# Compressed interaction network with MLP head over gathered embeddings

A Trainium2 kernel in raw Bass, and a series of changes to it. Each change is traced through the code, then its result is given.

The kernel gathers 32 embedding fields per sample, forms three interaction layers over 32 column pairs of 2 x 512, sums them over the embedding dimension and feeds three dense layers. Every engine walks the same 33 steps through `run_steps`, each of 32 slots on the tensor, vector and scalar engines: three peeled, a `Fori` of six trips with four steps each, then six peeled. In a step the vector engine makes layer 1 products of pair s and layer 2 products of pair s-1, and the tensor engine contracts them three slots later, while layer 0 of pair s+1 is prepared. The two PSUM halves of `wide` pass from tensor to scalar engine by numbered uses counted in `s_wide` and `s_took`, and `exch` passes by numbered events counted in `s_ev` and `s_taken`. The sync engine copies repeated field rows into `kept` through the DRAM scratch `x0_rows`, and the gpsimd engine gathers and sums the layer outputs.

## The inputs

The reference program's inputs, by name, type and shape:

~~~text
dense_ctx: float32 [2048, 16]
ids: int32 [2048, 32]
tbl_0: float32 [125000, 16]
tbl_1: float32 [12500, 16]
tbl_2: float32 [1000, 16]
tbl_3: float32 [1000, 16]
tbl_4: float32 [12500, 16]
tbl_5: float32 [1250, 16]
tbl_6: float32 [125000, 16]
tbl_7: float32 [12500, 16]
tbl_8: float32 [1000, 16]
tbl_9: float32 [1250, 16]
tbl_10: float32 [1250, 16]
tbl_11: float32 [1000, 16]
tbl_12: float32 [1250, 16]
tbl_13: float32 [1250, 16]
tbl_14: float32 [1250, 16]
tbl_15: float32 [125000, 16]
tbl_16: float32 [1000, 16]
tbl_17: float32 [125000, 16]
tbl_18: float32 [1250, 16]
tbl_19: float32 [12500, 16]
tbl_20: float32 [12500, 16]
tbl_21: float32 [1000, 16]
tbl_22: float32 [1000, 16]
tbl_23: float32 [12500, 16]
tbl_24: float32 [125000, 16]
tbl_25: float32 [12500, 16]
tbl_26: float32 [1250, 16]
tbl_27: float32 [1250, 16]
tbl_28: float32 [1000, 16]
tbl_29: float32 [125000, 16]
tbl_30: float32 [1000, 16]
tbl_31: float32 [12500, 16]
W_top1: float32 [208, 512]
b_top1: float32 [512]
W_top2: float32 [512, 256]
b_top2: float32 [256]
W_top3: float32 [256, 1]
L0_rec_W0: float32 [32, 32, 64]
L0_rec_W1: float32 [32, 64, 64]
L0_rec_W2: float32 [32, 64, 64]
~~~

## The kernel

This version passes the check below.

~~~python
from contextlib import ExitStack
import concourse.bass as bass
import numpy as np
from concourse import mybir
FP32 = mybir.dt.float32
F32R = mybir.dt.float32r
I32 = mybir.dt.int32
U32 = mybir.dt.uint32
ACT = mybir.ActivationFunctionType
ALU = mybir.AluOpType
AX = mybir.AxisListType
B, M, D, K = 2048, 32, 16, 64
NB = 128
BT = B // NB
BLK = 512
PAIRS = B * D // (2 * BLK)
H1, H2 = 512, 256
ND = 16
SHIFT_TILES = 5
NT = M * K // 128
DOUBLE = 8
SINGLE = NT - DOUBLE
PRODS = 4
BEHIND, AHEAD = 3, 4
REPEATED = list(range(6, NT, 3))
COPIED = [t for t in range(NT) if t not in REPEATED]
MLP = 3
STEP0, UNROLL, LOOPS = 3, 4, 6
FOLD = 128 * (SHIFT_TILES - 1) + M
LAST = PAIRS
LEAD = 4
SEQUENCE = {1: list(range(NT)), 2: list(range(DOUBLE, NT)) + list(range(DOUBLE))}
ORDER = ([(1, t) for t in SEQUENCE[1][:LEAD]]
         + [x for a, b in zip(SEQUENCE[2][:NT - LEAD], SEQUENCE[1][LEAD:]) for x in ((2, a), (1, b))]
         + [(2, t) for t in SEQUENCE[2][NT - LEAD:]])
SLOTS = len(ORDER)
ROWS_SLOT = {p - AHEAD: p for p, (layer, t) in enumerate(ORDER) if layer == 1 and t in REPEATED}
PREP_SLOT = 1
SQ_SLOT = {5: 0, 8: 1, 11: 2, 17: 3, 23: 4}
L0_SLOT = {8: 0, 12: 1, 16: 2, 21: 3, 26: 4}
SPLIT_HIGH_SLOT, SPLIT_LOW_SLOT = 22, 25
DENSE_SLOT = 20
MLP1_SLOT = {28: (0, 1), 29: (2, 3)}
MLP2_SLOT, MLP3_SLOT = 31, 4
X3_SLOT, X1_SLOT, X2_SLOT = 3, 27, 31
USES = len(REPEATED) + SHIFT_TILES + 1
USES_BEFORE = SHIFT_TILES + 1
def is_int(x):
    return isinstance(x, int)
def within(x, low, high):
    return not is_int(x) or low <= x <= high
class Step:
    def __init__(self, c, k):
        self.c, self.k = c, k
        self.s = UNROLL * c + (STEP0 + k)
        self.b = 2 * c + (STEP0 + k) // 2
        self.odd = (STEP0 + k) % 2
        evens = self.b + self.odd
        if is_int(self.s):
            self.event = 1 + 2 * max(self.b - 1, 0) + max(evens - 2, 0)
        else:
            self.event = 1 + 2 * (self.b - 1) + (evens - 2)
        self.use = USES * self.s + USES_BEFORE
        self.use_parity = (USES * (STEP0 + k) + USES_BEFORE) % 2
    def uses(self, slot):
        n = 0
        for t in range(slot + 1):
            found = []
            if t in ROWS_SLOT and self.unit(ROWS_SLOT[t]):
                found.append(("rows", self.unit(ROWS_SLOT[t])))
            if t in SQ_SLOT and within(self.s, 0, PAIRS - 2):
                found.append(("sums", SQ_SLOT[t]))
            if t == PREP_SLOT and within(self.s, 0, PAIRS - 2):
                found.append(("prep", None))
            n += len(found)
        n -= len(found)
        return [(kind, what, self.use + n + i, (self.use_parity + n + i) % 2)
                for i, (kind, what) in enumerate(found)]
    def use_of(self, kind, slot):
        return [index for k, _, index, _ in self.uses(slot) if k == kind][0]
    def of_parity(self, d):
        return self.c + ((STEP0 + self.k) // 2 + d) // 2 + 1
    def pair_parity(self, d):
        return (STEP0 + self.k + d) % 2
    def tile_parity(self, d=0):
        return ((STEP0 + self.k + d) // 2) % 2
    def at(self, d):
        if is_int(self.s):
            return peeled(self.s + d) if 0 <= self.s + d <= LAST else None
        return Step(self.c, self.k + d)
    def has(self, layer):
        return within(self.s, 0, PAIRS - 1) if layer == 1 else within(self.s, 1, LAST)
    def unit(self, pos):
        d, pos = pos // SLOTS, pos % SLOTS
        step = self.at(d) if d else self
        return Unit(step, pos) if step and step.has(ORDER[pos][0]) else None
class Unit:
    def __init__(self, step, pos):
        self.step, self.pos = step, pos
        self.layer, self.tile = ORDER[pos]
        d = 0 if self.layer == 1 else -1
        self.pair, self.pp, self.tp = step.s + d, step.pair_parity(d), step.tile_parity(d)
        self.first = self.tile == SEQUENCE[self.layer][0]
        self.last = self.tile == SEQUENCE[self.layer][-1]
        s = step.s
        before = sum(step.has(layer) for layer, _ in ORDER[:pos])
        self.index = (0 if is_int(s) and s == 0 else 2 * NT * s - NT) + before
        self.buf = before % PRODS
        self.place = self.tile - DOUBLE if self.tile >= DOUBLE else SINGLE + DOUBLE * self.pp + self.tile
def peeled(s):
    return Step((s - STEP0) // UNROLL, (s - STEP0) % UNROLL)
def run_steps(eng, one_step):
    for s in range(STEP0):
        one_step(None, peeled(s))
    with eng.Fori(0, LOOPS) as c:
        for k in range(UNROLL):
            one_step(c, Step(c, k))
    for s in range(STEP0 + UNROLL * LOOPS, LAST + 1):
        one_step(None, peeled(s))
def tower(nc, dense, ids, tables, w_top1, b_top1, w_top2, b_top2, w_top3, w0, w1, w2,
          sel_rows, sel_sums, sel_fold, identity, x0_rows, out):
    with ExitStack() as ctx:
        def sb(name, shape, dt=FP32):
            return ctx.enter_context(nc.sbuf_tensor(name, shape, dt))
        def pb(name, shape):
            return ctx.enter_context(nc.psum_tensor(name, shape, FP32))
        def sem(name):
            return ctx.enter_context(nc.semaphore(name))
        ident = sb("ident", [128, 128])
        ident_r = sb("ident_r", [128, 128], F32R)
        rows = sb("rows", [128, len(REPEATED) // 2, 128], F32R)
        sums = sb("sums", [64, SHIFT_TILES, 128], F32R)
        u = sb("u", [128, SHIFT_TILES, K])
        wk = {1: sb("w1s", [128, NT, K]), 2: sb("w2s", [128, NT, K])}
        wt_a = sb("wt_a", [128, H1])
        wt_b = sb("wt_b", [K + ND + 1, H1])
        wt2 = sb("wt2", [128, H1 // 128, H2])
        wt3 = sb("wt3", [128, H2 // 128])
        bt2 = sb("bt2", [128, H2 // 128])
        idx = [sb(f"idx{i}", [128, M], I32) for i in range(2)]
        emb = sb("emb", [128, M, D])
        parts = sb("parts", [128, D, 2, 2, M], F32R)
        x0 = [sb(f"x0_{i}", [128, 2 * BLK], F32R) for i in range(2)]
        sq = [sb(f"sq{i}", [128, 2, BLK]) for i in range(2)]
        xk = {l: [sb(f"x{l}_{i}", [128, 2, BLK]) for i in range(2)] for l in (1, 2)}
        x3 = [sb(f"x3_{i}", [128, BLK]) for i in range(2)]
        fields = sb("fields", [M, 2, BLK])
        prod = sb("prod", [128, PRODS, 2, BLK])
        kept = sb("kept", [128, SINGLE + 2 * DOUBLE, 2, BLK])
        mixed = sb("mixed", [128, B])
        dense_t = mixed[64:64 + ND + 1, :]
        y = mixed[96:97, :]
        z2 = sb("z2", [128, 2, BLK])
        z = {1: [mixed[0:64, i * BLK:(i + 1) * BLK] for i in range(2)], 2: [z2[:, i, :] for i in range(2)]}
        zh23 = sb("zh23", [128, 2, 2 * NB])
        zh = {1: mixed[0:64, 2 * BLK:2 * BLK + 2 * NB], 2: zh23[:, 0, :], 3: zh23[:, 1, :]}
        zr12, zr3, z3b = sb("zr12", [128, NB]), sb("zr3", [128, NB]), sb("z3b", [K, NB])
        z3_dense = sb("z3_dense", [K + ND + 1, NB])
        h1 = sb("h1", [128, H1 // 128, NB])
        h2 = sb("h2", [128, H2 // 128, NB])
        def stage(place, p, shape):
            n = int(np.prod(shape))
            flat = kept[0:p, place:place + -(-n // (2 * BLK)), :, :].rearrange("p s h n -> p (s h n)")[:, 0:n]
            return flat.rearrange("p (a b) -> p a b", b=shape[1])
        rows_raw = stage(0, 128, (len(REPEATED) // 2, 128))
        sums_raw = stage(1, 64, (SHIFT_TILES, 128))
        w0_in = stage(2, 128, (M * M // 128, K))
        dense_in = stage(3, 128, (BT, ND + 1))
        fold = stage(4, 128, (M * M // 128, FOLD))
        wide = pb("wide", [128, 2, 2, BLK])
        acc = [pb(f"acc{l}", [128, BLK]) for l in range(3)]
        exch = pb("exch", [128, BLK])
        WTOP_DMAS = 6
        s_ids = [sem(f"ids_loaded{i}") for i in range(2)]
        s_const = sem("consts_loaded")
        s_w0 = sem("w0_loaded")
        s_w12 = sem("w12_loaded")
        s_wtop = sem("wtop_loaded")
        s_gather = sem("gathered")
        s_go = sem("gather_may_start")
        s_sel = sem("selectors_ready")
        s_ones = sem("ones_ready")
        s_dtr = sem("dense_transposed")
        s_dt = sem("dense_t_ready")
        s_high = sem("high_ready")
        s_low = sem("low_ready")
        s_ev = sem("event_ready")
        s_taken = sem("event_taken")
        s_l0 = sem("l0_tile_done")
        s_wide = sem("wide_ready")
        s_took = sem("wide_taken")
        s_copied = {t: sem(f"rows_copied{t}") for t in COPIED}
        s_stored = sem("fields_stored")
        s_carry = sem("fields_seen")
        s_prod = sem("prod_ready")
        s_unit = sem("unit_done")
        s_x = {1: sem("x1_ready"), 2: sem("x2_ready"), 3: sem("x3_ready")}
        s_zm = {1: sem("z1_second"), 2: sem("z2_second")}
        s_z = {1: sem("z1_summed"), 2: sem("z2_summed"), 3: sem("z3_summed")}
        s_half = sem("z_halved")
        s_zr = sem("z_reduced")
        s_z3b = sem("z3_moved")
        s_z3 = sem("z3_joined")
        s_dense = sem("dense_picked")
        s_y = sem("y_ready")
        s_out = sem("out_stored")
        block = ctx.enter_context(nc.Block())
        @block.sync
        def _(sp):
            def load_ids(b, par):
                sp.dma_start(idx[par][:, :], ids[bass.ds(b * NB, NB), :]).then_inc(s_ids[par], 16)
            load_ids(0, 0)
            load_ids(1, 1)
            sp.dma_start(dense_in[:, :, 0:ND], dense.rearrange("(t p) f -> p t f", p=NB)).then_inc(s_const, 16)
            sp.dma_start(ident[:, :], identity).then_inc(s_const, 16)
            sp.dma_start(sums_raw[:, :, :], sel_sums).then_inc(s_const, 16)
            sp.dma_start(rows_raw[:, :, :], sel_rows).then_inc(s_const, 16)
            for l, w in ((1, w1), (2, w2)):
                for mi in range(2):
                    sp.dma_start(wk[l][64 * mi:64 * mi + 64, :, :],
                                 w.rearrange("(i two) h k -> two h i k", two=2)[mi]).then_inc(s_w12, 16)
            sp.dma_start(wt_a[:, :], w_top1[0:2 * K, :]).then_inc(s_wtop, 16)
            sp.dma_start(wt_b[0:K + ND, :], w_top1[2 * K:3 * K + ND, :]).then_inc(s_wtop, 16)
            sp.dma_start(wt_b[K + ND:K + ND + 1, :], b_top1.rearrange("(a n) -> a n", a=1)).then_inc(s_wtop, 16)
            sp.dma_start(wt2[:, :, :], w_top2.rearrange("(k p) n -> p k n", p=128)).then_inc(s_wtop, 16)
            sp.dma_start(wt3[:, :], w_top3.rearrange("(k p) n -> p (k n)", p=128),
                         allow_slow_non_contiguous=True).then_inc(s_wtop, 16)
            sp.dma_start(bt2[:, :], b_top2.rearrange("(k p) -> p k", p=128),
                         allow_slow_non_contiguous=True).then_inc(s_wtop, 16)
            def copy_rows(pair, pp, reader, t):
                if reader:
                    sp.wait_ge(s_prod, reader.index + 1)
                place = t - DOUBLE if t >= DOUBLE else SINGLE + DOUBLE * pp + t
                for r in range(2):
                    sp.dma_start(kept[64 * r:64 * r + 64, place, :, :],
                                 x0_rows[pp, 2 * t + r:2 * t + r + 1, :, :].to_broadcast([64, 2, BLK]))\
                        .then_inc(s_copied[t], 16)
            def store_fields(pair, pp, index):
                sp.wait_ge(s_took, index + 1)
                sp.dma_start(x0_rows[pp], fields[:, :, :]).then_inc(s_stored, 16)
            def await_fields(pair):
                sp.wait_ge(s_stored, 16 * (pair + 1))
                sp.sem_inc(s_carry, 1)
            store_fields(0, 0, 1)
            await_fields(0)
            for t in COPIED:
                if t < DOUBLE:
                    copy_rows(0, 0, None, t)
            def one_step(c, st):
                s, b = st.s, st.b
                if not st.odd:
                    if within(b, 2, BT):
                        sp.wait_ge(s_y, b - 1)
                        store(b - 2)
                    if within(b, 0, BT - 3):
                        sp.wait_ge(s_gather, 16 * M * (b + 1))
                        load_ids(b + 2, st.tile_parity())
                for t in COPIED:
                    if t >= DOUBLE and within(s, 0, PAIRS - 1):
                        copy_rows(s, st.pair_parity(0), st.unit(ORDER.index((2, t))), t)
                    if t == DOUBLE and within(s, 0, PAIRS - 2):
                        store_fields(s + 1, st.pair_parity(1), st.use_of("sums", min(SQ_SLOT)))
                if within(s, 0, PAIRS - 2):
                    await_fields(s + 1)
                    for t in COPIED:
                        if t < DOUBLE:
                            copy_rows(s + 1, st.pair_parity(1), st.unit(ORDER.index((2, t))), t)
            def store(b):
                sp.dma_start(out.rearrange("b one -> one b")[:, bass.ds(b * NB, NB)], y[:, bass.ds(b * NB, NB)])\
                    .then_inc(s_out, 16)
            run_steps(sp, one_step)
            sp.wait_ge(s_y, BT)
            store(BT - 1)
            sp.wait_ge(s_out, 16 * BT)
        @block.gpsimd
        def _(pool):
            def gather(b, par, nth, lo, hi):
                if lo == 0:
                    pool.wait_ge(s_ids[par], 16 * nth)
                    if not is_int(b) or b > 0:
                        pool.wait_ge(s_low, b)
                        pool.wait_ge(s_high, b)
                pool.sem_inc(s_go, 1)
                for m in range(lo, hi):
                    pool.indirect_dma_start(
                        emb[:, m, :], None, tables[m],
                        bass.IndirectOffsetOnAxis(ap=idx[par][:, m:m + 1].bitcast(U32), axis=0)
                    ).then_inc(s_gather, 16)
            def z_of_layer(l, pair, pp, tp, b):
                p = 64 * l
                a_half, b_half = xk[l][pp][0:p, 0, :], xk[l][pp][0:p, 1, :]
                pool.wait_ge(s_x[l], pair + 1)
                if pp == 0:
                    if not is_int(b) or b >= 2:
                        pool.wait_ge(s_half, 3 * (b - 1))
                    pool.tensor_tensor(z[l][tp], a_half, b_half, ALU.add).then_inc(s_z[l], 1)
                else:
                    pool.wait_ge(s_z[l], pair)
                    pool.tensor_tensor(z[l][tp], z[l][tp], a_half, ALU.add).then_inc(s_zm[l], 1)
                    pool.wait_ge(s_zm[l], b + 1)
                    pool.tensor_tensor(z[l][tp], z[l][tp], b_half, ALU.add).then_inc(s_z[l], 1)
            def z_reduce(b, tp):
                pool.wait_ge(s_z[1], 2 * b + 2)
                pool.wait_ge(s_z[2], 2 * b + 2)
                for l in (1, 2):
                    pool.tensor_tensor(zh[l], z[l][tp][:, 0:2 * NB], z[l][tp][:, 2 * NB:4 * NB], ALU.add)\
                        .then_inc(s_half, 1)
                pool.wait_ge(s_half, 3 * b + 2)
                pool.tensor_tensor(zr12[:, :], zh[2][:, 0:NB], zh[2][:, NB:2 * NB], ALU.add).then_inc(s_zr, 1)
                pool.wait_ge(s_zr, 3 * b + 1)
                pool.tensor_tensor(zr12[0:64, :], zh[1][:, 0:NB], zh[1][:, NB:2 * NB], ALU.add).then_inc(s_zr, 1)
                pool.wait_ge(s_x[3], 2 * b + 2)
                pool.tensor_tensor(x3[0][:, :], x3[0][:, :], x3[1][:, :], ALU.add).then_inc(s_z[3], 1)
                pool.wait_ge(s_z[3], b + 1)
                pool.tensor_tensor(zh[3], x3[0][:, 0:2 * NB], x3[0][:, 2 * NB:4 * NB], ALU.add).then_inc(s_half, 1)
                pool.wait_ge(s_half, 3 * b + 3)
                pool.tensor_tensor(zr3[:, :], zh[3][:, 0:NB], zh[3][:, NB:2 * NB], ALU.add).then_inc(s_zr, 1)
                pool.wait_ge(s_zr, 3 * b + 3)
            def join_z3(b):
                pool.wait_ge(s_z3b, b + 1)
                pool.tensor_tensor(z3_dense[0:K, :], zr3[0:K, :], z3b[:, :], ALU.add).then_inc(s_z3, 1)
            pool.memset(dense_in[:, :, ND:ND + 1], 1.0).then_inc(s_ones, 1)
            gather(0, 0, 1, 0, M)
            gather(1, 1, 1, 0, M // 2)
            z_of_layer(1, 0, 0, 0, 0)
            def one_step(c, st):
                s, b = st.s, st.b
                if st.odd:
                    if within(b, 1, BT):
                        z_reduce(b - 1, st.tile_parity(-2))
                    if within(b, 0, BT - 3):
                        gather(b + 2, st.tile_parity(), st.of_parity(2), 0, M // 2)
                    if within(b, 1, BT):
                        join_z3(b - 1)
                else:
                    if within(b, 0, BT - 2):
                        gather(b + 1, st.tile_parity(2), None, M // 2, M)
                    if within(b, 2, BT):
                        pool.wait_ge(s_y, b - 1)
                if within(s, 0, PAIRS - 2):
                    z_of_layer(1, s + 1, st.pair_parity(1), st.tile_parity(1), b + st.odd)
                if within(s, 0, PAIRS - 1):
                    z_of_layer(2, s, st.pair_parity(0), st.tile_parity(), b)
            run_steps(pool, one_step)
            pool.wait_ge(s_y, BT - 1)
            z_reduce(BT - 1, (BT - 1) % 2)
            join_z3(BT - 1)
        @block.scalar
        def _(act):
            act.dma_start(w0_in[:, :, :], w0.rearrange("m h k -> (m h) k").rearrange("(a p) k -> p a k", p=128))\
                .then_inc(s_w0, 16)
            act.dma_start(fold[:, :, :], sel_fold).then_inc(s_w0, 16)
            def split_high(b):
                act.wait_ge(s_gather, 16 * M * (b + 1))
                nc.scalar.copy(parts[:, :, :, 0, :],
                               emb[:, :, :].rearrange("p m d -> p d m").unsqueeze(2)
                               .to_broadcast([128, D, 2, M])).then_inc(s_high, 1)
            def take_x0(index, buf, pp):
                act.wait_ge(s_wide, index + 1)
                nc.scalar.copy(x0[pp][:, :], wide[:, buf, :, :].rearrange("p h n -> p (h n)")).then_inc(s_took, 1)
            def square(index, buf, t, pair):
                p = 128 if t < SHIFT_TILES - 1 else M
                if t >= 2:
                    act.wait_ge(s_l0, SHIFT_TILES * pair + t - 1)
                elif not is_int(pair) or pair > 0:
                    act.wait_ge(s_l0, SHIFT_TILES * pair - t)
                act.wait_ge(s_wide, index + 1)
                if t == 0:
                    if not is_int(pair) or pair > 0:
                        act.wait_ge(s_stored, 16 * pair)
                    nc.scalar.copy(fields[:, :, :], wide[0:M, buf, :, :])
                nc.scalar.activation(sq[t % 2][0:p, :, :], wide[0:p, buf, :, :], ACT.Square).then_inc(s_took, 1)
            def evacuate(layer, st, d):
                nxt, pair, pp = layer + 1, st.s + d, st.pair_parity(d)
                if layer == 0:
                    act.wait_ge(s_l0, SHIFT_TILES * (pair + 1))
                else:
                    last = (st if layer == 1 else st.at(-1)).unit(ORDER.index((layer, SEQUENCE[layer][-1])))
                    act.wait_ge(s_unit, last.index + 1)
                if nxt == 3:
                    if pp == 0 and not (is_int(pair) and pair < 2):
                        act.wait_ge(s_half, 3 * (st.b - 1))
                    nc.scalar.activation(x3[pp][:, :], acc[2][:, :], ACT.Relu).then_inc(s_x[3], 1)
                    return
                if not is_int(pair) or pair >= 2:
                    user = st.at(-1).unit(ORDER.index((nxt, SEQUENCE[nxt][-1])))
                    act.wait_ge(s_prod, user.index + 1)
                    act.wait_ge(s_z[nxt], pair - 1)
                for half in range(2):
                    for copy in range(2):
                        last = nc.scalar.activation(xk[nxt][pp][64 * copy:64 * copy + 64, half, :],
                                                    acc[layer][64 * half:64 * half + 64, :], ACT.Relu)
                last.then_inc(s_x[nxt], 1)
            def keep_rows(index, buf, q):
                step = q.step if q.tile >= DOUBLE else q.step.at(-1)
                reader = step and step.unit(ORDER.index((2, q.tile)))
                if reader:
                    act.wait_ge(s_prod, reader.index + 1)
                act.wait_ge(s_wide, index + 1)
                nc.scalar.copy(kept[:, q.place, :, :], wide[:, buf, :, :]).then_inc(s_took, 1)
            def mlp_inputs(b):
                nc.scalar.copy(z3_dense[K:K + ND + 1, :], dense_t[:, bass.ds(b * NB, NB)]).then_inc(s_dense, 1)
                act.wait_ge(s_zr, 3 * b + 3)
                nc.scalar.copy(z3b[:, :], zr3[K:2 * K, :]).then_inc(s_z3b, 1)
            def mlp_event(e, n, b):
                act.wait_ge(s_ev, e + 1)
                if n == 0:
                    nc.scalar.activation(h1[:, :, :], exch[:, :].rearrange("p (m b) -> p m b", b=NB),
                                         ACT.Relu).then_inc(s_taken, 1)
                elif n == 1:
                    for j in range(H2 // 128):
                        last = nc.scalar.activation(h2[:, j, :], exch[:, j * NB:(j + 1) * NB], ACT.Relu,
                                                    bias=bt2[:, j:j + 1])
                    last.then_inc(s_taken, 1)
                else:
                    nc.scalar.copy(y[:, bass.ds(b * NB, NB)], exch[0:1, 0:NB]).then_inc(s_taken, 1)
                    act.wait_ge(s_taken, e + 1)
                    act.sem_inc(s_y, 1)
            act.wait_ge(s_ev, 1)
            nc.scalar.copy(u[:, 0:SHIFT_TILES - 1, :],
                           exch[:, 0:(SHIFT_TILES - 1) * K].rearrange("p (t k) -> p t k", k=K))
            nc.scalar.copy(u[0:M, SHIFT_TILES - 1, :],
                           exch[0:M, (SHIFT_TILES - 1) * K:SHIFT_TILES * K]).then_inc(s_taken, 1)
            split_high(0)
            take_x0(0, 0, 0)
            for t in range(SHIFT_TILES):
                square(1 + t, (1 + t) % 2, t, 0)
            evacuate(0, peeled(0), 0)
            act.wait_ge(s_wtop, 16 * WTOP_DMAS)
            def one_step(c, st):
                s, b, e = st.s, st.b, st.event
                for slot in range(SLOTS):
                    for kind, what, index, buf in st.uses(slot):
                        if kind == "rows":
                            keep_rows(index, buf, what)
                        elif kind == "sums":
                            square(index, buf, what, s + 1)
                        else:
                            take_x0(index, buf, st.pair_parity(1))
                    if slot == SPLIT_HIGH_SLOT and not st.odd and within(b, 0, BT - 2):
                        split_high(b + 1)
                    if st.odd and within(b, 1, BT):
                        if slot == DENSE_SLOT:
                            mlp_inputs(b - 1)
                        if slot in (max(MLP1_SLOT), MLP2_SLOT):
                            mlp_event(e, int(slot == MLP2_SLOT), b - 1)
                            e = e + 1
                    if not st.odd and slot == MLP3_SLOT and within(b, 2, BT):
                        mlp_event(e, 2, b - 2)
                        e = e + 1
                    if slot == X3_SLOT and within(s, 2, LAST):
                        evacuate(2, st, -2)
                    if slot == X1_SLOT and within(s, 0, PAIRS - 2):
                        evacuate(0, st, 1)
                    if slot == X2_SLOT and within(s, 0, PAIRS - 1):
                        evacuate(1, st, 0)
            run_steps(act, one_step)
            act.wait_ge(s_unit, 2 * NT * PAIRS)
            nc.scalar.activation(x3[1][:, :], acc[2][:, :], ACT.Relu).then_inc(s_x[3], 1)
            mlp_inputs(BT - 1)
            e = peeled(LAST).event + 1
            for n in range(MLP):
                mlp_event(e + n, n, BT - 1)
        @block.vector
        def _(dve):
            dve.wait_ge(s_const, 16 * 4)
            nc.vector.tensor_copy(sums[:, :, :], sums_raw[:, :, :]).then_inc(s_sel, 1)
            nc.vector.tensor_copy(rows[:, :, :], rows_raw[:, :, :]).then_inc(s_sel, 1)
            nc.vector.tensor_copy(ident_r[:, :], ident[:, :]).then_inc(s_sel, 1)
            dve.wait_ge(s_dtr, 1)
            nc.vector.tensor_copy(dense_t, wide[0:ND + 1, :, :, :].rearrange("p a b c -> p (a b c)"))\
                .then_inc(s_dt, 1)
            def split_low(b):
                dve.wait_ge(s_high, b + 1)
                nc.vector.tensor_tensor(parts[:, :, :, 1, :],
                                        emb[:, :, :].rearrange("p m d -> p d m").unsqueeze(2)
                                        .to_broadcast([128, D, 2, M]),
                                        parts[:, :, :, 0, :].bitcast(FP32), ALU.subtract).then_inc(s_low, 1)
            split_low(0)
            def products(q):
                if q.first:
                    dve.wait_ge(s_x[q.layer], q.pair + 1)
                if q.layer == 1 and q.tile in COPIED:
                    dve.wait_ge(s_copied[q.tile], 32 * (q.pair + 1))
                elif q.layer == 1:
                    dve.wait_ge(s_took, q.step.use_of("rows", q.pos - AHEAD) + 1)
                if not is_int(q.index) or q.index >= PRODS:
                    dve.wait_ge(s_unit, q.index - PRODS + 1)
                nc.vector.tensor_tensor(prod[:, q.buf, :, :], kept[:, q.place, :, :],
                                        xk[q.layer][q.pp][:, :, :], ALU.mult).then_inc(s_prod, 1)
            def one_step(c, st):
                for slot in range(SLOTS):
                    if slot == SPLIT_LOW_SLOT and not st.odd and within(st.b, 0, BT - 2):
                        split_low(st.b + 1)
                    q = st.unit(slot)
                    if q:
                        products(q)
            run_steps(dve, one_step)
        @block.tensor
        def _(pe):
            mm = nc.tensor.matmul
            def exchange(e):
                pe.wait_ge(s_taken, e)
            def buffer(index):
                if not is_int(index) or index >= 2:
                    pe.wait_ge(s_took, index - 1)
            def transpose(index, buf, pp, b):
                buffer(index)
                if pp == 0:
                    pe.wait_ge(s_low, b + 1)
                for i in range(D // 2):
                    last = mm(wide[:, buf, i // 4, i % 4 * NB:(i % 4 + 1) * NB],
                              parts[:, D // 2 * pp + i, :, :, :].rearrange("p a b m -> p (a b m)"), ident_r[:, :],
                              start=True, stop=True)
                last.then_inc(s_wide, 1)
            def sum_fields(index, buf, t, pp):
                buffer(index)
                for half in range(2):
                    last = mm(wide[:, buf, half, :], sums[:, t, :], x0[pp][0:64, half * BLK:(half + 1) * BLK],
                              start=True, stop=True)
                last.then_inc(s_wide, 1)
            def l0_tile(index, t, pair):
                p = 128 if t < SHIFT_TILES - 1 else M
                pe.wait_ge(s_took, index + 1)
                if t == 0 and not (is_int(pair) and pair == 0):
                    pe.wait_ge(s_x[1], pair)
                for half in range(2):
                    last = mm(acc[0][64 * half:64 * half + 64, :], u[0:p, t, :], sq[t % 2][0:p, half, :],
                              start=t == 0, stop=t == SHIFT_TILES - 1)
                last.then_inc(s_l0, 1)
            def repeat_rows(index, buf, q):
                buffer(index)
                n = REPEATED.index(q.tile)
                p = 64 * (n % 2)
                for half in range(2):
                    last = mm(wide[:, buf, half, :], rows[p:p + 64, n // 2, :],
                              x0[q.pp][p:p + 64, half * BLK:(half + 1) * BLK], start=True, stop=True)
                last.then_inc(s_wide, 1)
            def contract(q):
                pe.wait_ge(s_prod, q.index + 1)
                if q.first and not (is_int(q.pair) and q.pair == 0):
                    pe.wait_ge(s_x[q.layer + 1], q.pair)
                for half in range(2):
                    last = mm(acc[q.layer][64 * half:64 * half + 64, :], wk[q.layer][:, q.tile, :],
                              prod[:, q.buf, half, :], start=q.first, stop=q.last)
                last.then_inc(s_unit, 1)
            def mlp1(e, chunks, b):
                if 0 in chunks:
                    exchange(e)
                    pe.wait_ge(s_zr, 3 * (b + 1))
                    pe.wait_ge(s_z3, b + 1)
                    pe.wait_ge(s_dense, b + 1)
                for m in chunks:
                    c = slice(m * 128, (m + 1) * 128)
                    mm(exch[:, c], wt_a[:, c], zr12[:, :], start=True, stop=False)
                    last = mm(exch[:, c], wt_b[:, c], z3_dense[:, :], start=False, stop=True)
                if H1 // 128 - 1 in chunks:
                    last.then_inc(s_ev, 1)
            def mlp2(e):
                exchange(e)
                for j in range(H2 // 128):
                    for k in range(H1 // 128):
                        last = mm(exch[:, j * NB:(j + 1) * NB], wt2[:, k, j * 128:(j + 1) * 128], h1[:, k, :],
                                  start=k == 0, stop=k == H1 // 128 - 1)
                last.then_inc(s_ev, 1)
            def mlp3(e):
                exchange(e)
                for k in range(H2 // 128):
                    last = mm(exch[0:1, 0:NB], wt3[:, k:k + 1], h2[:, k, :], start=k == 0, stop=k == H2 // 128 - 1)
                last.then_inc(s_ev, 1)
            pe.wait_ge(s_const, 16 * 4)
            pe.wait_ge(s_ones, 1)
            for b in range(BT):
                last = nc.tensor.transpose(wide[0:ND + 1, b // 8, b // 4 % 2, (b % 4) * NB:(b % 4 + 1) * NB],
                                           dense_in[:, b, :], ident[:, :])
            last.then_inc(s_dtr, 1)
            pe.wait_ge(s_w0, 16 * 2)
            for t in range(SHIFT_TILES):
                p = 128 if t < SHIFT_TILES - 1 else M
                for a in range(M * M // 128):
                    last = mm(exch[0:p, t * K:(t + 1) * K], fold[:, a, t * 128:t * 128 + p], w0_in[:, a, :],
                              start=a == 0, stop=a == M * M // 128 - 1)
            last.then_inc(s_ev, 1)
            pe.wait_ge(s_sel, 3)
            pe.wait_ge(s_taken, 1)
            pe.wait_ge(s_dt, 1)
            transpose(0, 0, 0, 0)
            pe.wait_ge(s_took, 1)
            for t in range(SHIFT_TILES):
                sum_fields(1 + t, (1 + t) % 2, t, 0)
                if t:
                    l0_tile(t, t - 1, 0)
            l0_tile(SHIFT_TILES, SHIFT_TILES - 1, 0)
            pe.wait_ge(s_w12, 16 * 4)
            pe.wait_ge(s_wtop, 16 * WTOP_DMAS)
            def one_step(c, st):
                s, b, e = st.s, st.b, st.event
                for slot in range(SLOTS):
                    behind = st.unit(slot - BEHIND)
                    if behind:
                        contract(behind)
                    if slot in L0_SLOT and within(s, 0, PAIRS - 2):
                        t = L0_SLOT[slot]
                        l0_tile(st.use_of("sums", [x for x in SQ_SLOT if SQ_SLOT[x] == t][0]), t, s + 1)
                    if slot == min(SQ_SLOT) and within(s, 0, PAIRS - 2):
                        pe.wait_ge(s_took, st.use_of("prep", PREP_SLOT) + 1)
                    for kind, what, index, buf in st.uses(slot):
                        if kind == "rows":
                            repeat_rows(index, buf, what)
                        elif kind == "prep":
                            transpose(index, buf, st.pair_parity(1), b + st.odd)
                        else:
                            sum_fields(index, buf, what, st.pair_parity(1))
                    if st.odd and within(b, 1, BT):
                        if slot in MLP1_SLOT:
                            mlp1(e, MLP1_SLOT[slot], b - 1)
                            if slot == max(MLP1_SLOT):
                                e = e + 1
                        if slot == MLP2_SLOT:
                            mlp2(e)
                            e = e + 1
                    if not st.odd and slot == MLP3_SLOT and within(b, 2, BT):
                        mlp3(e)
                        e = e + 1
            run_steps(pe, one_step)
            for i in range(BEHIND):
                contract(peeled(LAST).unit(SLOTS - BEHIND + i))
            e = peeled(LAST).event + 1
            for chunks in MLP1_SLOT.values():
                mlp1(e, chunks, BT - 1)
            mlp2(e + 1)
            mlp3(e + 2)
def kernel(**inputs):
    import numpy as _np
    import concourse.bacc as _bacc
    from concourse import mybir as _mybir
    from concourse.bass_utils import run_bass_kernel_spmd as _run
    nc = _bacc.Bacc("TRN2", target_bir_lowering=False, num_devices=1)
    arrays = {}
    def dram(name, a):
        a = _np.ascontiguousarray(a)
        arrays[f"in_{name}"] = a
        return nc.dram_tensor(f"in_{name}", a.shape, _mybir.dt.from_np(a.dtype), kind="ExternalInput").ap()
    args = {n: dram(n, inputs[n]) for n in inputs}
    p = _np.arange(128)[:, None, None]
    tile = _np.array(REPEATED).reshape(-1, 2).T[_np.arange(128) // 64][:, :, None]
    q = _np.arange(128)[None, None, :]
    sel_rows = (p % M == 2 * tile + q // 64).astype(_np.float32)
    p, t = p[:64], _np.arange(SHIFT_TILES)[None, :, None]
    shift = 4 * t + q // M
    sel_sums = ((p % M == q % M) | (p % M == (q % M + shift) % M)).astype(_np.float32)
    m, h = _np.arange(M)[:, None, None], _np.arange(M)[None, :, None]
    col = _np.arange(FOLD)[None, None, :]
    shift, a = col // M, col % M
    z = (a + shift) % M
    pair = ((m == a) & (h == z)) | ((m == z) & (h == a) & (shift < M // 2))
    own = 1.0 * ((m == a) & (h == a)) - 0.5 * ((m == a) ^ (h == a))
    sel_fold = _np.where(shift == 0, own, 0.5 * pair).astype(_np.float32)
    sel_fold = sel_fold.reshape(M * M // 128, 128, FOLD).transpose(1, 0, 2)
    x0_rows = nc.dram_tensor("x0_rows", (2, M, 2, BLK), FP32, kind="Internal").ap()
    out = nc.dram_tensor("out_0", (B, 1), FP32, kind="ExternalOutput").ap()
    tower(nc, args["dense_ctx"], args["ids"], [args[f"tbl_{f}"] for f in range(M)],
          args["W_top1"], args["b_top1"], args["W_top2"], args["b_top2"], args["W_top3"],
          args["L0_rec_W0"], args["L0_rec_W1"], args["L0_rec_W2"],
          dram("sel_rows", sel_rows), dram("sel_sums", sel_sums), dram("sel_fold", sel_fold),
          dram("identity", _np.eye(128, dtype=_np.float32)), x0_rows, out)
    r = _run(nc, [arrays], core_ids=[0])
    return r.results[0]["out_0"]
~~~

## The check

Each version is built for the chip and then run in the instruction-level simulator with its race detector on. The run must end, and the outputs must be finite and agree with the reference within bounds. A version can fail by a data race (a PSUM bank conflict among them), a semaphore race, a deadlock, NaN or inf, wrong values, a read of memory that it has not written, or a refusal by the build. The simulator fills memory that was never written with NaN and refuses most reads of bytes that still belong to an earlier tile.

## Change 1, to the kernel above

~~~diff
--- before.py
+++ after.py
@@ -21,7 +21,7 @@
 DOUBLE = 8
 SINGLE = NT - DOUBLE
 PRODS = 4
-BEHIND, AHEAD = 3, 4
+BEHIND, AHEAD = 3, 2
 REPEATED = list(range(6, NT, 3))
 COPIED = [t for t in range(NT) if t not in REPEATED]
 MLP = 3
@@ -36,8 +36,9 @@
 SLOTS = len(ORDER)
 ROWS_SLOT = {p - AHEAD: p for p, (layer, t) in enumerate(ORDER) if layer == 1 and t in REPEATED}
 PREP_SLOT = 1
-SQ_SLOT = {5: 0, 8: 1, 11: 2, 17: 3, 23: 4}
-L0_SLOT = {8: 0, 12: 1, 16: 2, 21: 3, 26: 4}
+SQ_SLOT = {5: 0, 10: 1, 13: 2, 19: 3, 25: 4}
+L0_SLOT = {9: 0, 13: 1, 17: 2, 22: 3, 28: 4}
+FULL_SLOT = 7
 SPLIT_HIGH_SLOT, SPLIT_LOW_SLOT = 22, 25
 DENSE_SLOT = 20
 MLP1_SLOT = {28: (0, 1), 29: (2, 3)}
~~~

The change lowers `AHEAD` to 2, moves entries of `SQ_SLOT` and `L0_SLOT` to later slots, and adds an unread constant `FULL_SLOT`. Two things are to be checked: whether the last `l0_tile`, at slot 28, can finish while the scalar engine waits on `s_l0` at `X1_SLOT` 27, and whether `products` still waits on `s_took` for the `keep_rows` copy it reads.

At `X1_SLOT` 27 the scalar engine runs `evacuate(0, st, 1)`, which waits for `SHIFT_TILES * (pair + 1)` on `s_l0`: all five tiles of pair s+1. The fifth stands at slot 28 of the tensor engine, after `contract(behind)` and ahead of `mlp1`. That `contract` takes the unit of slot 25, whose product needs the unit of slot 21 contracted, done at slot 24, and a row copy by the sync engine. `l0_tile` needs `s_took` for the sums use at slot 25, which precedes slot 27 on the scalar engine. Nothing up to that call comes from scalar slot 27 or later, so the wait ends.

`ROWS_SLOT` now maps slots 7, 13, 19, 25 to units 9, 15, 21, 27. One prep, five sums and four rows make ten uses, equal to `USES`. `products` looks up `q.step.use_of("rows", q.pos - AHEAD)` in the same table. Each use raises `s_took` once, and the PSUM page of the Trainium skill states that the scalar queue is strict FIFO and that engine-attached increments fire on completion. The awaited count therefore includes the `keep_rows` copy.

Verdict: it passes the check.

Result: the version passed the check.

## Change 2, to the kernel above

~~~diff
--- before.py
+++ after.py
@@ -8,7 +8,6 @@
 U32 = mybir.dt.uint32
 ACT = mybir.ActivationFunctionType
 ALU = mybir.AluOpType
-AX = mybir.AxisListType
 B, M, D, K = 2048, 32, 16, 64
 NB = 128
 BT = B // NB
@@ -40,8 +39,8 @@
 L0_SLOT = {8: 0, 12: 1, 16: 2, 21: 3, 26: 4}
 SPLIT_HIGH_SLOT, SPLIT_LOW_SLOT = 22, 25
 DENSE_SLOT = 20
-MLP1_SLOT = {28: (0, 1), 29: (2, 3)}
-MLP2_SLOT, MLP3_SLOT = 31, 4
+MLP1_SLOT = {28: (0, 1, 2, 3)}
+MLP2_SLOT, MLP3_SLOT = 31, 5
 X3_SLOT, X1_SLOT, X2_SLOT = 3, 27, 31
 USES = len(REPEATED) + SHIFT_TILES + 1
 USES_BEFORE = SHIFT_TILES + 1
~~~

The change drops the alias `AX`, issues all four `mlp1` chunks at slot 28, and moves `MLP3_SLOT` to 5. Two things are to be checked: whether `s_ev` and `s_taken` still pass `exch` between tensor and scalar engines in one event order, and whether `mlp3` and its `mlp_event` at slot 5 can complete without needing work that waits on `s_y`.

In an odd step `mlp1(e, (0, 1, 2, 3), b - 1)` runs once at slot 28. Chunk 0 calls `exchange(e)`, chunk 3 raises `s_ev`, and `e` rises because 28 is `max(MLP1_SLOT)`. The scalar engine takes event e at slot 28 and e+1 at slot 31, and `mlp2` at slot 31 waits for `s_taken` at e+1. Even steps add one event at slot 5 on both engines. The final loop over `MLP1_SLOT.values()` makes one `mlp1` call. Both engines count one order.

In an even step sync and gpsimd wait for `s_y` at b-1, raised after the slot 5 event. Ahead of that event, `keep_rows` waits for the product of (2, 6), slot 30 of step s-1. `square` waits for `16 * pair` on `s_stored`, pairs 0 to s, whose last store sync issued in step s-1. `evacuate(2, st, -2)` needs `z_reduce(b - 2)`, also in step s-1. `contract` at slot 5 takes slot 2, whose rows sync copied in step s-1. None of this stands behind the `s_y` waits of step s, so the event completes.

Verdict: it passes the check.

Result: the version passed the check.

## Change 3, on top of change 1

~~~diff
--- before.py
+++ after.py
@@ -8,7 +8,6 @@
 U32 = mybir.dt.uint32
 ACT = mybir.ActivationFunctionType
 ALU = mybir.AluOpType
-AX = mybir.AxisListType
 B, M, D, K = 2048, 32, 16, 64
 NB = 128
 BT = B // NB
@@ -21,7 +20,7 @@
 DOUBLE = 8
 SINGLE = NT - DOUBLE
 PRODS = 4
-BEHIND, AHEAD = 3, 2
+BEHIND, AHEAD = 3, 4
 REPEATED = list(range(6, NT, 3))
 COPIED = [t for t in range(NT) if t not in REPEATED]
 MLP = 3
@@ -43,9 +42,9 @@
 DENSE_SLOT = 20
 MLP1_SLOT = {28: (0, 1), 29: (2, 3)}
 MLP2_SLOT, MLP3_SLOT = 31, 4
-X3_SLOT, X1_SLOT, X2_SLOT = 3, 27, 31
-USES = len(REPEATED) + SHIFT_TILES + 1
-USES_BEFORE = SHIFT_TILES + 1
+X3_SLOT, X1_SLOT, X2_SLOT = 3, 29, 31
+USES = len(REPEATED) + SHIFT_TILES + 2
+USES_BEFORE = SHIFT_TILES + 2
 def is_int(x):
     return isinstance(x, int)
 def within(x, low, high):
@@ -73,6 +72,8 @@
                 found.append(("sums", SQ_SLOT[t]))
             if t == PREP_SLOT and within(self.s, 0, PAIRS - 2):
                 found.append(("prep", None))
+            if t == FULL_SLOT and within(self.s, 0, PAIRS - 2):
+                found.append(("fields", None))
             n += len(found)
         n -= len(found)
         return [(kind, what, self.use + n + i, (self.use_parity + n + i) % 2)
@@ -130,7 +131,7 @@
         ident = sb("ident", [128, 128])
         ident_r = sb("ident_r", [128, 128], F32R)
         rows = sb("rows", [128, len(REPEATED) // 2, 128], F32R)
-        sums = sb("sums", [64, SHIFT_TILES, 128], F32R)
+        sums = sb("sums", [64, SHIFT_TILES + 1, 128], F32R)
         u = sb("u", [128, SHIFT_TILES, K])
         wk = {1: sb("w1s", [128, NT, K]), 2: sb("w2s", [128, NT, K])}
         wt_a = sb("wt_a", [128, H1])
@@ -164,7 +165,7 @@
             flat = kept[0:p, place:place + -(-n // (2 * BLK)), :, :].rearrange("p s h n -> p (s h n)")[:, 0:n]
             return flat.rearrange("p (a b) -> p a b", b=shape[1])
         rows_raw = stage(0, 128, (len(REPEATED) // 2, 128))
-        sums_raw = stage(1, 64, (SHIFT_TILES, 128))
+        sums_raw = stage(1, 64, (SHIFT_TILES + 1, 128))
         w0_in = stage(2, 128, (M * M // 128, K))
         dense_in = stage(3, 128, (BT, ND + 1))
         fold = stage(4, 128, (M * M // 128, FOLD))
@@ -260,7 +261,7 @@
                     if t >= DOUBLE and within(s, 0, PAIRS - 1):
                         copy_rows(s, st.pair_parity(0), st.unit(ORDER.index((2, t))), t)
                     if t == DOUBLE and within(s, 0, PAIRS - 2):
-                        store_fields(s + 1, st.pair_parity(1), st.use_of("sums", min(SQ_SLOT)))
+                        store_fields(s + 1, st.pair_parity(1), st.use_of("fields", FULL_SLOT))
                 if within(s, 0, PAIRS - 2):
                     await_fields(s + 1)
                     for t in COPIED:
@@ -366,10 +367,6 @@
                 elif not is_int(pair) or pair > 0:
                     act.wait_ge(s_l0, SHIFT_TILES * pair - t)
                 act.wait_ge(s_wide, index + 1)
-                if t == 0:
-                    if not is_int(pair) or pair > 0:
-                        act.wait_ge(s_stored, 16 * pair)
-                    nc.scalar.copy(fields[:, :, :], wide[0:M, buf, :, :])
                 nc.scalar.activation(sq[t % 2][0:p, :, :], wide[0:p, buf, :, :], ACT.Square).then_inc(s_took, 1)
             def evacuate(layer, st, d):
                 nxt, pair, pp = layer + 1, st.s + d, st.pair_parity(d)
@@ -399,6 +396,11 @@
                     act.wait_ge(s_prod, reader.index + 1)
                 act.wait_ge(s_wide, index + 1)
                 nc.scalar.copy(kept[:, q.place, :, :], wide[:, buf, :, :]).then_inc(s_took, 1)
+            def take_fields(index, buf, st):
+                if st:
+                    act.wait_ge(s_stored, 16 * (st.s + 1))
+                act.wait_ge(s_wide, index + 1)
+                nc.scalar.copy(fields[:, :, :], wide[0:M, buf, :, :]).then_inc(s_took, 1)
             def mlp_inputs(b):
                 nc.scalar.copy(z3_dense[K:K + ND + 1, :], dense_t[:, bass.ds(b * NB, NB)]).then_inc(s_dense, 1)
                 act.wait_ge(s_zr, 3 * b + 3)
@@ -424,8 +426,9 @@
                            exch[0:M, (SHIFT_TILES - 1) * K:SHIFT_TILES * K]).then_inc(s_taken, 1)
             split_high(0)
             take_x0(0, 0, 0)
+            take_fields(1, 1, None)
             for t in range(SHIFT_TILES):
-                square(1 + t, (1 + t) % 2, t, 0)
+                square(2 + t, t % 2, t, 0)
             evacuate(0, peeled(0), 0)
             act.wait_ge(s_wtop, 16 * WTOP_DMAS)
             def one_step(c, st):
@@ -436,8 +439,10 @@
                             keep_rows(index, buf, what)
                         elif kind == "sums":
                             square(index, buf, what, s + 1)
+                        elif kind == "prep":
+                            take_x0(index, buf, st.pair_parity(1))
                         else:
-                            take_x0(index, buf, st.pair_parity(1))
+                            take_fields(index, buf, st)
                     if slot == SPLIT_HIGH_SLOT and not st.odd and within(b, 0, BT - 2):
                         split_high(b + 1)
                     if st.odd and within(b, 1, BT):
@@ -587,11 +592,12 @@
             pe.wait_ge(s_dt, 1)
             transpose(0, 0, 0, 0)
             pe.wait_ge(s_took, 1)
+            sum_fields(1, 1, SHIFT_TILES, 0)
             for t in range(SHIFT_TILES):
-                sum_fields(1 + t, (1 + t) % 2, t, 0)
+                sum_fields(2 + t, t % 2, t, 0)
                 if t:
-                    l0_tile(t, t - 1, 0)
-            l0_tile(SHIFT_TILES, SHIFT_TILES - 1, 0)
+                    l0_tile(1 + t, t - 1, 0)
+            l0_tile(1 + SHIFT_TILES, SHIFT_TILES - 1, 0)
             pe.wait_ge(s_w12, 16 * 4)
             pe.wait_ge(s_wtop, 16 * WTOP_DMAS)
             def one_step(c, st):
@@ -611,7 +617,8 @@
                         elif kind == "prep":
                             transpose(index, buf, st.pair_parity(1), b + st.odd)
                         else:
-                            sum_fields(index, buf, what, st.pair_parity(1))
+                            sum_fields(index, buf, what if kind == "sums" else SHIFT_TILES,
+                                       st.pair_parity(1))
                     if st.odd and within(b, 1, BT):
                         if slot in MLP1_SLOT:
                             mlp1(e, MLP1_SLOT[slot], b - 1)
@@ -650,6 +657,8 @@
     p, t = p[:64], _np.arange(SHIFT_TILES)[None, :, None]
     shift = 4 * t + q // M
     sel_sums = ((p % M == q % M) | (p % M == (q % M + shift) % M)).astype(_np.float32)
+    alone = (p % M == q % M).astype(_np.float32)
+    sel_sums = _np.concatenate([sel_sums, alone], axis=1)
     m, h = _np.arange(M)[:, None, None], _np.arange(M)[None, :, None]
     col = _np.arange(FOLD)[None, None, :]
     shift, a = col // M, col % M
~~~

The change gives `fields` its own selector and use of `wide` at `FULL_SLOT`, restores `AHEAD` to 4, moves `X1_SLOT` to 29 and drops `AX`. Two things are to be checked: whether use indices and buffer parities agree between engines across loop iterations with `USES` at 11, and whether `take_fields` and `store_fields` order every write and read of `fields` through `s_stored` and `s_took`.

The prologue makes seven uses of `wide`: the transpose at 0, fields at 1, sums at 2 to 6, and `USES_BEFORE` is 7. A step makes prep at slot 1, rows and sums at 5, fields at 7, sums at 10, 13, 19, 25 and rows at 11, 17, 23: eleven, equal to `USES`. Tensor and scalar engines both loop over `st.uses(slot)`, and sync looks up `st.use_of("fields", FULL_SLOT)` in that list. Four steps of a `Fori` trip make 44 uses, an even number, so the parity computed from `k` alone holds in every trip.

`take_fields` is the only writer of `fields`. For pair s+1 it waits for `16 * (st.s + 1)` on `s_stored`, which is 16 for each store of pairs 0 to s, so the previous DMA has finished reading. `store_fields` then waits for the fields use in `s_took`. The first write has no earlier reader, and `store_fields(0, 0, 1)` waits for `s_took` at 2, the fields use of the prologue. The store of pair s belongs to sync's step s-1, or to its prologue for pair 0, so the scalar wait at slot 7 needs nothing later than itself.

Verdict: it passes the check.

Result: the version passed the check.

## Change 4, on top of change 3

~~~diff
--- before.py
+++ after.py
@@ -8,6 +8,7 @@
 U32 = mybir.dt.uint32
 ACT = mybir.ActivationFunctionType
 ALU = mybir.AluOpType
+AX = mybir.AxisListType
 B, M, D, K = 2048, 32, 16, 64
 NB = 128
 BT = B // NB
@@ -20,7 +21,7 @@
 DOUBLE = 8
 SINGLE = NT - DOUBLE
 PRODS = 4
-BEHIND, AHEAD = 3, 4
+BEHIND, AHEAD = 3, 2
 REPEATED = list(range(6, NT, 3))
 COPIED = [t for t in range(NT) if t not in REPEATED]
 MLP = 3
~~~

The change lowers `AHEAD` from 4 to 2, so each repeated-row use of `wide` comes two slots later, and restores the alias `AX`. Two things are to be checked: whether `repeat_rows` and the `fields` use, both at slot 7, take the same indices and buffers on every engine, and whether each `keep_rows` copy into `kept` completes before `products` reads it.

With `AHEAD` 2, `ROWS_SLOT` holds slots 7, 13, 19 and 25. `uses` appends "rows" before "fields", so with prep at index u and sums 0 at u+1, slot 7 gives rows u+2 and fields u+3. The step still makes eleven uses. Tensor and scalar engines loop over the same list, and sync's `use_of("fields", FULL_SLOT)` returns u+3. The two uses have opposite parity and so different halves of `wide`. `buffer` for u+3 waits for `s_took` at u+2, reached at scalar slot 5, so the tensor engine fills both halves without needing scalar slot 7.

Tile 6 of layer 1 is read at slot 9, where `products` waits for `use_of("rows", 7) + 1`, that is u+3. Only the `keep_rows` copy of use u+2 brings `s_took` there, because the Trainium skill's PSUM page gives the scalar queue as strict FIFO with increments on completion. Before overwriting, `keep_rows` waits for the last layer 2 reader: slot 30 of the previous step for tile 6, and slots 6, 12, 18 for tiles 9, 12, 15, all ahead of the copies at 13, 19, 25.

Verdict: it passes the check.

Result: the version passed the check.

## Change 5, to the kernel above

~~~diff
--- before.py
+++ after.py
@@ -99,7 +99,7 @@
         self.step, self.pos = step, pos
         self.layer, self.tile = ORDER[pos]
         d = 0 if self.layer == 1 else -1
-        self.pair, self.pp, self.tp = step.s + d, step.pair_parity(d), step.tile_parity(d)
+        self.pair, self.pp = step.s + d, step.pair_parity(d)
         self.first = self.tile == SEQUENCE[self.layer][0]
         self.last = self.tile == SEQUENCE[self.layer][-1]
         s = step.s
@@ -128,8 +128,8 @@
             return ctx.enter_context(nc.semaphore(name))
         ident = sb("ident", [128, 128])
         ident_r = sb("ident_r", [128, 128], F32R)
-        rows = sb("rows", [128, len(REPEATED) // 2, 128], F32R)
-        sums = sb("sums", [64, SHIFT_TILES, 128], F32R)
+        rows = sb("rows", [2 * M, len(REPEATED), 128], F32R)
+        sums = sb("sums", [2 * M, SHIFT_TILES, 128], F32R)
         u = sb("u", [128, SHIFT_TILES, K])
         wk = {1: sb("w1s", [128, NT, K]), 2: sb("w2s", [128, NT, K])}
         wt_a = sb("wt_a", [128, H1])
~~~

The change removes the `tp` attribute from `Unit` and redeclares `rows` as `[2 * M, len(REPEATED), 128]` and `sums` with `2 * M` partitions. Two things are to be checked: whether `rows` agrees in shape with `rows_raw` in the vector copy and with the slices in `repeat_rows`, and whether no remaining code reads `tp` from a `Unit`.

`rows` now has 2 * 32 = 64 partitions of four entries. `rows_raw` stays `stage(0, 128, (len(REPEATED) // 2, 128))`, which is 128 partitions of two entries. The vector block copies one whole into the other with `nc.vector.tensor_copy(rows[:, :, :], rows_raw[:, :, :])`. Both sides hold 32768 elements, but the Trainium skill's SBUF page states that an operand's partitions come from dim 0 and that an instruction carries a single count of active channels. One copy cannot read 128 partitions and write 64, so the build refuses it there. The copy of `sums` before it is sound, since `2 * M` is the 64 that `sums_raw` has.

A second mismatch sits in `repeat_rows`: for odd `n`, `rows[p:p + 64, n // 2, :]` starts at partition 64 of a 64-partition tensor. It belongs to the tensor block, which follows the vector block, so the copy is met first.

`products`, `contract`, `keep_rows` and `repeat_rows` read `pp`, `place`, `buf`, `index` and the like from a `Unit`. The `tp` in `z_of_layer` and `z_reduce` is a parameter, so that removal is harmless.

Verdict: the build refuses it.

Result: the version was refused by the build.

~~~text
AssertionError: tensor_copy partition size mismatch: AP[0] has 64 partitions, AP[1] has 128 partitions
  line 662, in kernel: tower(nc, args["dense_ctx"], args["ids"], [args[f"tbl_{f}"] for f in range(M)],
  line 464, in tower: @block.vector
  line 468, in _: nc.vector.tensor_copy(rows[:, :, :], rows_raw[:, :, :]).then_inc(s_sel, 1)
~~~

## Change 6, to the kernel above

~~~diff
--- before.py
+++ after.py
@@ -586,6 +586,7 @@
             pe.wait_ge(s_dt, 1)
             transpose(0, 0, 0, 0)
             pe.wait_ge(s_took, 1)
+            pe.wait_ge(s_taken, 1)
             for t in range(SHIFT_TILES):
                 sum_fields(1 + t, (1 + t) % 2, t, 0)
                 if t:
@@ -642,11 +643,11 @@
         arrays[f"in_{name}"] = a
         return nc.dram_tensor(f"in_{name}", a.shape, _mybir.dt.from_np(a.dtype), kind="ExternalInput").ap()
     args = {n: dram(n, inputs[n]) for n in inputs}
-    p = _np.arange(128)[:, None, None]
-    tile = _np.array(REPEATED).reshape(-1, 2).T[_np.arange(128) // 64][:, :, None]
+    p = _np.arange(2 * M)[:, None, None]
+    tile = _np.array(REPEATED)[None, :, None]
     q = _np.arange(128)[None, None, :]
     sel_rows = (p % M == 2 * tile + q // 64).astype(_np.float32)
-    p, t = p[:64], _np.arange(SHIFT_TILES)[None, :, None]
+    t = _np.arange(SHIFT_TILES)[None, :, None]
     shift = 4 * t + q // M
     sel_sums = ((p % M == q % M) | (p % M == (q % M + shift) % M)).astype(_np.float32)
     m, h = _np.arange(M)[:, None, None], _np.arange(M)[None, :, None]
~~~

The change adds a wait on `s_taken` before the first `sum_fields` loop and builds `sel_rows` on the host over `2 * M` partitions with one entry per repeated tile. Two things are to be checked: whether `sel_rows` has the layout that the load into `rows_raw` and the slices in `repeat_rows` expect, and whether `s_taken` reaches 1 without work queued behind the added wait.

The host array `sel_rows` now has shape (64, 4, 128), while `rows_raw` is 128 partitions of 2 x 128. Both hold 32768 elements, so the load pairs them in order: partition P, entry j receives host row P // 2 for repeated tile number 2 * (P % 2) + j. For tile 6, `repeat_rows` reads `rows[0:64, 0, :]` and needs ones at partitions 12 and 44, the high and low parts of field 12, for output columns below 64. Even partitions now hold host row P / 2 for tile 6, giving a one at 24. Odd partitions hold tile 12, where host row 24 lands at 49. The matmul sums the high part of field 24 and the low part of field 17.

The tensor engine already passes `pe.wait_ge(s_taken, 1)` before `transpose(0, 0, 0, 0)`. The scalar engine raises `s_taken` with its second copy into `u`, after waiting only for `s_ev`. The added wait is met at once, and the run ends.

`keep_rows` puts the wrong fields into `kept`, layers 1 and 2 multiply by them, and the output is wrong with no race.

Verdict: it gives wrong values.

Result: the version gave wrong values.

~~~text
output 0 (2048, 1): relative error 3.117e-01 (under 2e-2 is asked for); farthest at (1727, 0): 16.555265426635742 for 40.5087890625
~~~
